# A change to a kernel

A Trainium2 kernel in raw Bass. Each change is traced through the code before it is run; then its result is given, and at the end why.

## The reference

~~~python
import numpy as np
import jax
import jax.numpy as jnp
def _softmax(x, axis=-1):
    return jax.nn.softmax(x, axis=axis)
def _gelu(x):
    return jax.nn.gelu(x, approximate=True)
def _silu(x):
    return jax.nn.silu(x)
def _sigmoid(x):
    return jax.nn.sigmoid(x)
def _layernorm(x, axis=-1, eps=1e-05):
    m = jnp.mean(x, axis=axis, keepdims=True)
    v = jnp.var(x, axis=axis, keepdims=True)
    return (x - m) / jnp.sqrt(v + eps)
def _scatter_add(tgt, idx, src, axis=0):
    return tgt.at[idx].add(src)
def _segment_sum(src, seg, n):
    return jax.ops.segment_sum(src, seg, n)
kernel_name = 'mk_adj_resnorm_d2_adj_r2_f3fcbd'
def setup_inputs(seed: int=0):
    np.random.seed(seed)
    _w = jnp.asarray
    def _rec_inputs():
        import jax
        import jax.numpy as jnp
        _gk = jax.random.key(seed)
        x = 7.22e-05 + 1 * jax.random.normal(jax.random.fold_in(_gk, 1), (16, 512, 128), jnp.float32)
        _a = jax.random.bernoulli(jax.random.fold_in(_gk, 2), 0.03125, (512, 512))
        _a = jnp.logical_or(_a, jnp.swapaxes(_a, -1, -2))
        _a = jnp.logical_or(_a, jnp.eye(512, dtype=bool))
        _af = _a.astype(jnp.float32)
        _af = _af * jax.random.uniform(jax.random.fold_in(_gk, 3), (512, 512), jnp.float32, 0.05, 0.000976562)
        adj = _af
        return (x, adj)
    x, adj = _rec_inputs()
    def _L0_gnn_setup():
        import jax, jax.numpy as jnp
        import numpy as np
        N_STEPS = 8
        SPATIAL_SCALE = 1.0
        key = jax.random.key(seed)
        ks = jax.random.split(key, 6)
        B, N, D = (32, 512, 128)
        x = jax.random.normal(ks[0], (B, N, D), dtype=jnp.float32)
        adj_mx = jax.random.uniform(ks[1], (N, N), dtype=jnp.float32) / N
        alpha_train = jnp.ones((N,), dtype=jnp.float32)
        w = jnp.eye(D, dtype=jnp.float32) + 0.01 * jax.random.normal(ks[2], (D, D), dtype=jnp.float32)
        d = jax.random.uniform(ks[3], (D,), dtype=jnp.float32)
        fc_in_w = jax.random.normal(ks[4], (D, D), dtype=jnp.float32) * (1.0 / np.sqrt(D))
        fc_in_b = jnp.zeros((D,), dtype=jnp.float32)
        return {'x': x, 'adj_mx': adj_mx, 'alpha_train': alpha_train, 'w': w, 'd': d, 'fc_in_w': fc_in_w, 'fc_in_b': fc_in_b, 'vt': 0}
    _L0_gnn_all = _L0_gnn_setup()
    _L0_gnn_in = {k: v for k, v in _L0_gnn_all.items() if k in ('alpha_train', 'w', 'd', 'fc_in_w', 'fc_in_b')}
    del _L0_gnn_all
    def _L1_gnn_setup():
        import jax, jax.numpy as jnp
        import numpy as np
        B, N, D_IN, HID, D_OUT = (64, 512, 128, 128, 128)
        key = jax.random.key(seed)
        kf, ka, kw1, kw2 = jax.random.split(key, 4)
        features = jax.random.normal(kf, (B, N, D_IN), dtype=jnp.float32)
        A = jax.random.uniform(ka, (N, N), dtype=jnp.float32)
        A = 0.5 * (A + A.T)
        lim1 = float(np.sqrt(6.0 / (D_IN + HID)))
        lim2 = float(np.sqrt(6.0 / (HID + D_OUT)))
        W1 = jax.random.uniform(kw1, (D_IN, HID), minval=-lim1, maxval=lim1, dtype=jnp.float32)
        b1 = jnp.zeros((HID,), jnp.float32)
        W2 = jax.random.uniform(kw2, (HID, D_OUT), minval=-lim2, maxval=lim2, dtype=jnp.float32)
        b2 = jnp.zeros((D_OUT,), jnp.float32)
        return {'features': features, 'A': A, 'W1': W1, 'b1': b1, 'W2': W2, 'b2': b2}
    _L1_gnn_all = _L1_gnn_setup()
    _L1_gnn_in = {k: v for k, v in _L1_gnn_all.items() if k in ('W1', 'b1', 'W2', 'b2')}
    del _L1_gnn_all
    return {'x': x, 'adj': adj, 'L0_gnn_alpha_train': _L0_gnn_in['alpha_train'], 'L0_gnn_w': _L0_gnn_in['w'], 'L0_gnn_d': _L0_gnn_in['d'], 'L0_gnn_fc_in_w': _L0_gnn_in['fc_in_w'], 'L0_gnn_fc_in_b': _L0_gnn_in['fc_in_b'], 'L1_gnn_W1': _L1_gnn_in['W1'], 'L1_gnn_b1': _L1_gnn_in['b1'], 'L1_gnn_W2': _L1_gnn_in['W2'], 'L1_gnn_b2': _L1_gnn_in['b2']}
def reference(x, adj, L0_gnn_alpha_train, L0_gnn_w, L0_gnn_d, L0_gnn_fc_in_w, L0_gnn_fc_in_b, L1_gnn_W1, L1_gnn_b1, L1_gnn_W2, L1_gnn_b2):
    import jax
    import jax.numpy as jnp
    def _L0_gnn_ref(x, adj_mx, alpha_train, w, d, fc_in_w, fc_in_b, vt):
        import jax, jax.numpy as jnp
        import numpy as np
        N_STEPS = 8
        SPATIAL_SCALE = 1.0
        x0 = jax.lax.stop_gradient(x)
        h = jnp.einsum('bnd,ed->bne', x, fc_in_w) + fc_in_b
        alph = jax.nn.sigmoid(alpha_train)[:, None]
        d_clamped = jnp.clip(d, 0.0, 1.0)
        w_eff = w * d_clamped @ w.T
        dt = jnp.float32(SPATIAL_SCALE / N_STEPS)
        def euler_step(h, _):
            ax = jnp.einsum('nm,bmd->bnd', adj_mx, h)
            f = alph * 0.5 * (ax - h) + h @ w_eff - h + x0
            return (h + dt * f, None)
        h, _ = jax.lax.scan(euler_step, h, None, length=N_STEPS)
        return h
    def _L1_gnn_ref(features, A, W1, b1, W2, b2):
        import jax, jax.numpy as jnp
        import numpy as np
        B, N, D_IN, HID, D_OUT = (64, 512, 128, 128, 128)
        deg = jnp.sum(A, axis=0) + jnp.sum(A, axis=1) - jnp.diagonal(A)
        d_inv_sqrt = jnp.where(deg > 0, jax.lax.rsqrt(deg), 0.0)
        L = jnp.diag(deg) - A
        L_norm = d_inv_sqrt[:, None] * L * d_inv_sqrt[None, :]
        _, U = jnp.linalg.eigh(L_norm)
        agg = jnp.einsum('mn,bnd->bmd', U.T, features)
        h = jax.nn.relu(agg @ W1 + b1)
        out = h @ W2 + b2
        return jnp.einsum('nm,bmd->bnd', U, out)
    x = _layernorm(x + _L0_gnn_ref(x, adj, L0_gnn_alpha_train, L0_gnn_w, L0_gnn_d, L0_gnn_fc_in_w, L0_gnn_fc_in_b, 0), axis=-1)
    x = _layernorm(x + _L1_gnn_ref(x, adj, L1_gnn_W1, L1_gnn_b1, L1_gnn_W2, L1_gnn_b2), axis=-1)
    return x
_drawn_inputs = setup_inputs
def setup_inputs(seed=0):
    import zlib
    import numpy as np
    out = dict(_drawn_inputs(seed))
    spreads = {'L0_gnn_alpha_train': (1.0, 0.2),
     'L0_gnn_fc_in_b': (0.0, 0.1),
     'L1_gnn_b1': (0.0, 0.1),
     'L1_gnn_b2': (0.0, 0.1)}
    factors = {}
    for name, (base, spread) in spreads.items():
        noise = np.random.default_rng([zlib.crc32(name.encode()), seed]).standard_normal(out[name].shape)
        drawn = base * np.exp(spread * noise) if base else spread * noise
        out[name] = jnp.asarray(drawn.astype(out[name].dtype))
    for name, factor in factors.items():
        out[name] = (out[name] * factor).astype(out[name].dtype)
    return out
~~~

## The kernel

This version passes the check below. Parts that the changes do not touch are left out, as marked.

~~~python
import math
import numpy as np
import concourse.bass as bass
from concourse import mybir
from contextlib import ExitStack
F32 = mybir.dt.float32
ALU = mybir.AluOpType
ACT = mybir.ActivationFunctionType
AX = mybir.AxisListType
P = 128
N = 512
T = N // P
# ... lines 13 to 15 left out
STEPS = 8
BINOMIAL = [[math.comb(n, i) for i in range(STEPS + 1)] for n in range(STEPS + 1)]
DT = 1.0 / STEPS
LEAF = 16
# ... lines 20 to 29 left out
PANEL = 16
# ... lines 31 to 59 left out
        self.eng, self.sem, self.n = eng, sem, 0
# ... lines 61 to 63 left out
    def post(self, ins):
        ins.then_inc(self.sem, 1)
        self.n += 1
    def sync(self):
        self.eng.wait_ge(self.sem, self.n)
    def mark(self, ins):
        self.post(ins)
        return self.n
    def wait(self, number):
        self.eng.wait_ge(self.sem, number)
    def restart(self):
        self.sync()
        self.eng.sem_clear(self.sem)
        self.n = 0
# ... lines 78 to 82 left out
def eig_gnn(nc, x, adj, alpha, w, d, fcw, fcb, W1, b1, W2, b2, consts, out, stop=99):
    ctx = ExitStack()
    with ctx:
        def sb(name, shape):
            return ctx.enter_context(nc.sbuf_tensor(name, shape, F32))
        def sem(name):
            return ctx.enter_context(nc.semaphore(name))
        ps = [ctx.enter_context(nc.psum_tensor(f"ps{i}", [P, N], F32)) for i in range(8)]
        ident = sb("ident", [P, P + 1])
        iota = sb("iota", [P, N])
        G = sb("G", [P, STEPS, P])
# ... lines 94 to 98 left out
        lower = sb("lower", [P, P])
        before = sb("before", [P, T, N])
        notafter = sb("notafter", [P, T, N])
        ones = sb("ones", [P, P])
# ... lines 103 to 106 left out
        dcol = sb("dcol", [P, 1])
# ... lines 108 to 117 left out
        cI = sb("cI", [P, P])
        sparks = sb("sparks", [P, P])
        swap = sb("swap", [2 * PANEL, 2 * PANEL])
        A = sb("A", [P, T, N])
        AsT = sb("AsT", [P, T, N])
        UR = sb("UR", [P, 2 * T * N])
# ... lines 124 to 129 stand in the diff
        erow = sb("erow", [P, N + 2])
        am = sb("am", [P, N + 8])
        qrow = sb("qrow", [P, N])
        small = sb("small", [P, 64])
# ... lines 134 to 155 left out
        c4 = sb("c4", [P, 16, T])
        tables_loaded = sem("tables_loaded")
        adj_loaded = sem("adj_loaded")
        weights_loaded = sem("weights_loaded")
# ... lines 160 to 166 left out
        degrees_ready = sem("degrees_ready")
        degree_roots_ready = sem("degree_roots_ready")
        inverse_roots_ready = sem("inverse_roots_ready")
        inverse_roots_row_ready = sem("inverse_roots_row_ready")
# ... lines 171 to 181 stand in the diff
        y_ready = sem("y_ready")
        cy_ready = sem("cy_ready")
        z_ready = sem("z_ready")
        s_ready = sem("s_ready")
        panel_ready = sem("panel_ready")
        panel_copied = sem("panel_copied")
        panel_added = sem("panel_added")
# ... lines 189 to 220 left out
        gate_ready = sem("gate_ready")
        scaled_adj_ready = sem("scaled_adj_ready")
        leaf_vectors_ready = sem("leaf_vectors_ready")
        constants_ready = sem("constants_ready")
        euler_ready = sem("euler_ready")
        euler_stored = sem("euler_stored")
        powers_ready = sem("powers_ready")
        offsets_ready = sem("offsets_ready")
        offsets_scaled = sem("offsets_scaled")
        terms_ready = sem("terms_ready")
# ... lines 231 to 305 left out
        def while_leaves_left(eng, more, ready, sweep, after=None):
# ... lines 307 to 309 left out
            with eng.Fori(0, CHUNKS):
                eng.reg_load(left, more[0:1, 0:1].bitcast(mybir.dt.int32))
                with eng.If_ne(left, 0):
                    with eng.Fori(0, SWEEPS):
                        sweep()
                    if after:
# ... lines 316 to 325 stand in the diff
        mats = [A, Vt]
        def tiles_on(k):
            return slice((k + 1) // P, T)
        def window_of(k):
            tp = (k + 1) // P
            return tp, T - tp, (k + 1) % P
        def panels():
            for kb in range(PANEL, N - 1, PANEL):
                tp, n_on, pp = window_of(kb)
                if kb + 3 + n_on < N - 1:
                    yield kb, tp, n_on
        first_pair, current = [0] * N, [0] * N
        for i, (kb, tp, n_on) in enumerate(panels()):
# ... lines 339 to 341 left out
        def panel_stage(k):
            kb = k - k % PANEL
            if kb in panel_at and k - kb < 3 + panel_at[kb][2]:
                return (kb, k - kb) + panel_at[kb]
            return None
# ... lines 347 to 353 stand in the diff
        ones_chain = h[:, 2, 3 * N:3 * N + 36].rearrange("p (t v) -> p t v", t=T)
        offset_cols, binomials, offsets = (h[:, 2, 3 * N + 40 + 12 * i:3 * N + 49 + 12 * i] for i in range(3))
        offset_rows = h[0:STEPS + 1, 2, 3 * N + P:3 * N + 2 * P]
        ones_rows = h[0:STEPS + 1, 3, 3 * N:4 * N]
        offset_field = sib[:, 0:T, :]
        terms = [G[:, i, :] for i in range(STEPS)] + [fcwT[:, :]]
# ... lines 360 to 366 left out
        def _(sp):
            sp.dma_start(m1[:, :, :], adj.rearrange("(j p) n -> p j n", p=P)).then_inc(adj_loaded, 16)
            sp.dma_start(ident[:, :], consts["c_ident"]).then_inc(tables_loaded, 16)
            sp.dma_start(lower[:, :], consts["c_lower"]).then_inc(tables_loaded, 16)
            sp.dma_start(al4[:, :], alpha.rearrange("(j p) -> p j", p=P), allow_slow_non_contiguous=True).then_inc(alpha_loaded, 16)
            for dst, src in ((dcol, d), (b1col, b1), (fcbcol, fcb)):
                sp.dma_start(dst[:, :], src.rearrange("(p o) -> p o", o=1)).then_inc(weights_loaded, 16)
# ... lines 374 to 411 left out
        def _(pe):
# ... lines 413 to 432 left out
            def euler():
# ... lines 434 to 515 left out
                for grp in range(4):
# ... lines 517 to 537 left out
                    for third in (2, 1, 0):
                        for m in range(T):
                            pe.wait_ge(euler_stored, n if m == 0 else n - 1)
# ... lines 541 to 548 left out
                            for i in range(4):
                                for r in range(STEP3):
                                    last = nc.tensor.matmul(ps[6 + n % 2][:, tile(i)], Zt[r][i][:, tile(m)], terms[STEP3 * third + r],
                                                            start=(third == 2 and r == 0), stop=(r == STEP3 - 1 and (third == 2 or i == 3)))
                                if i < 3:
                                    yield
# ... lines 555 to 560 stand in the diff
                tp, n_on, pp = window_of(k)
                first, npend = first_pair[k], k - first_pair[k]
                final = k == N - 2
# ... lines 564 to 613 stand in the diff
                    if step == 0 and adds_done:
                        pe.wait_ge(panel_added, adds_done)
                    if step < 2:
                        if step == 1:
                            pe.wait_ge(panel_copied, 2 * index + 1)
# ... lines 619 to 627 stand in the diff
                        if step == 2:
                            pe.wait_ge(panel_copied, 2 * index + 2)
                        else:
                            pe.wait_ge(panel_added, adds_done)
# ... lines 632 to 639 stand in the diff
            nc.tensor.matmul(ps[0][:, 0:1], ident[:, 0:1].broadcast_to([P, P]), small[:, 40:41], start=True, stop=True)
            for j in range(T):
                at = slice(max(j * P, 1), (j + 1) * P)
# ... lines 643 to 646 left out
            def count_left():
                take(pe, left_ready)
                nc.tensor.matmul(ps[0][0:1, 0:1], qs[:, 8:9], ones[0:NL, 0:1], start=True, stop=True).then_inc(left_summed, 1)
# ... lines 650 to 658 left out
            for li, b in enumerate(LEVELS):
                final = b == N
# ... lines 661 to 793 left out
        def _(pool):
            nc.gpsimd.memset(UR[:, :], 0.0).then_inc(pairs_zeroed, 1)
# ... lines 796 to 799 left out
            for j in range(STEPS + 1):
                nc.gpsimd.memset(binomials[:, j:j + 1], float(BINOMIAL[STEPS][j]))
            pool.wait_ge(tables_loaded, 16 * 2)
            ts(cI[:, :], ident[:, 0:P], (1.0 - DT) / DT, None, ALU.mult)
# ... lines 804 to 829 stand in the diff
            pool.wait_ge(tridiagonal_ready, 1)
            z(nc.gpsimd.tensor_copy(Vt[:, :, :], pairs[:, :, :, 0]))
            z.restart()
            nc.gpsimd.tensor_copy(U, Vt[:, :, :]).then_inc(vectors_packed, 1)
            cos_r, nsin_r = rots[:, 1, :], rots[:, 2, :]
            over_rows = lambda v: v.unsqueeze(1).broadcast_to([NL, LEAF, LEAF])
            def products():
# ... lines 837 to 856 left out
        def _(act):
# ... lines 858 to 868 left out
            def euler():
# ... lines 870 to 928 left out
                for grp in range(4):
                    cols = slice(grp * N, (grp + 1) * N)
                    for i in range(4):
                        for r in range(STEP3):
# ... lines 933 to 935 left out
                            nc.scalar.activation(Zt[r][i], ps[6 + n % 2][:, :], ACT.Copy).then_inc(euler_stored, 1)
                            n += 1
                            yield
                    for third in (2, 1, 0):
                        for m in range(T):
# ... lines 941 to 943 left out
                            nc.scalar.activation(middle[:, m, :] if third == 1 else h[:, m, cols], ps[6 + n % 2][:, :],
                                                 ACT.Copy).then_inc(euler_stored, 1)
                            n += 1
# ... lines 947 to 957 stand in the diff
                    kb, step, index, t0, n0 = stage
                    if step < 2 + n0:
# ... lines 960 to 970 stand in the diff
            if stop <= 2:
                return
            def sweep():
                take(act, shift_square_ready)
                nc.scalar.activation(qs[:, 1:2], qs[:, 0:1], ACT.Sqrt).then_inc(shift_root_ready, 1)
                take(act, pair_square_ready)
                nc.scalar.activation(qs[:, 3:4], qs[:, 2:3], ACT.Sqrt).then_inc(pair_root_ready, 1)
                take(act, sweep_squares_ready)
                nc.scalar.activation(roots[:, 1, :, :], roots[:, 0, :, :], ACT.Sqrt).then_inc(sweep_roots_ready, 1)
# ... lines 980 to 986 left out
            for li, b in enumerate(LEVELS):
                act.wait_ge(z_squares_ready, li + 1)
                nc.scalar.activation(rows[9][:, 1:N + 1], rows[4][:, 1:N + 1], ACT.Sqrt).then_inc(z_roots_ready, 1)
# ... lines 990 to 1028 left out
        def _(dve):
# ... lines 1030 to 1073 left out
            dve.wait_ge(pairs_zeroed, 1)
            dve.wait_ge(constants_ready, 1)
            h_.post(nc.vector.tensor_copy(small[:, 40:41], A[:, 0, 0:1]))
            h_.post(nc.vector.tensor_copy(column_of(0, slice(1, T), 1), A[:, 1:T, 0]))
# ... lines 1078 to 1114 stand in the diff
                    if step < 2 + n0:
                        state["panel"] += 1
                    if step >= 3:
                        j = t0 + step - 3
                        dve.wait_ge(panel_ready, state["panel"] - (1 if step < 2 + n0 else 0))
                        tt(mats[1 - current[k]][:, j, kb:N], mats[current[k]][:, j, kb:N], ps[5][:, kb:N], ALU.add).then_inc(panel_added, 1)
# ... lines 1121 to 1215 stand in the diff
                    op0=ALU.mult, op1=ALU.add).then_inc(x_ready, 1)
            for k in range(N - 1):
                if k == 2:
                    a4, na4 = c4[:, 14, :], c4[:, 15, :]
# ... lines 1220 to 1223 left out
                    ts(na4, a4, -1.0, None, ALU.mult).then_inc(gate_ready, 1)
# ... lines 1225 to 1228 left out
            for j in range(T):
                first = max(j * P, 1)
# ... lines 1231 to 1924 left out
~~~

## The check

Each version is built for the chip and then run in the instruction-level simulator with its race detector on. The run must end, and the outputs must be finite and agree with the reference within bounds. A version can fail by a data race, a semaphore race, a deadlock, NaN or inf, wrong values, a read of memory that it has not written, or a refusal by the build. The simulator fills memory that was never written with NaN and refuses most reads of bytes that still belong to an earlier tile. The race detector takes semaphore waits and drains, with what follows from them, as order. Queue order serves between TensorE's matmuls and transposes, except in the row-tile case below; on another engine it does not order a compute instruction's write after an earlier compute instruction's read, whatever the distance. It also counts as data races, when nothing orders them, two engines on one PSUM bank and 32-partition quadrant, reads included; two matmuls from different row tiles of one tiling mode into one bank and quadrant; and two Pool instructions in which different Q7 cores both read or both write the same 16 partitions, the cores being counted from each operand's start partition. A wait on an engine's compute instruction covers its earlier compute instructions. Most reads of SBUF or PSUM bytes last written under another tensor's name are refused, padding included.

## Change 1, to the kernel above

~~~diff
--- before.py
+++ after.py
@@ -124,6 +124,7 @@
         U = UR[:, 0:T * N].rearrange("p (t n) -> p t n", t=T)
         m3 = UR[:, T * N:2 * T * N].rearrange("p (t n) -> p t n", t=T)
         pairs = UR[:, :].rearrange("p (t n s) -> p t n s", t=T, s=2)
+        flat = UR[:, :].rearrange("p (t m) -> p t m", t=T)
         m1 = sb("m1", [P, T, N])
         m2 = sb("m2", [P, T, N])
         drow = sb("drow", [P, N])
@@ -171,11 +172,18 @@
         pairs_zeroed = sem("pairs_zeroed")
         x_ready = sem("x_ready")
         row_ready = sem("row_ready")
-        square_ready = sem("square_ready")
-        norm2_ready = sem("norm2_ready")
         root_ready = sem("root_ready")
         xm_ready = sem("xm_ready")
         r_ready = sem("r_ready")
+        e_ready = sem("e_ready")
+        signs_ready = sem("signs_ready")
+        invb_ready = sem("invb_ready")
+        mb_ready = sem("mb_ready")
+        t_ready = sem("t_ready")
+        beta_ready = sem("beta_ready")
+        u1_ready = sem("u1_ready")
+        u_ready = sem("u_ready")
+        y_done = sem("y_done")
         y0_ready = sem("y0_ready")
         dots_ready = sem("dots_ready")
         pivot_row_ready = sem("pivot_row_ready")
@@ -316,10 +324,10 @@
                         after()
                     take(eng, ready)
         NOTE = small[:, 23:24]
-        S0, RN, Q, RQ, HRQ, RB, SG, GT, SGB, INVB, BETA, U1, TMP, K2, SQ, CPART, HAL, CORR1 = (small[:, i:i + 1] for i in range(18))
-        NA = small[:, 30:32]
-        N2, AL = NA[:, 0:1], NA[:, 1:2]
-        corr, y, z, ucN, tcol, y0, acorr = (c4[:, i, :] for i in range(7))
+        S0, RN, Q, RQ, HK, RB, SG, GT, GZ, INVB, NINVB, U1, TMP, P0, BETAQ, RB0, HAL = (small[:, i:i + 1] for i in range(17))
+        NA, CY = small[:, 44:49], small[:, 50:52]
+        XN, N2, AL = (NA[:, i:i + 1] for i in (2, 3, 4))
+        corr, y, z, ucN, tcol, y0, acorr, yq = (c4[:, i, :] for i in range(8))
         MB, SPART = small[:, 32:33], small[:, 33:34]
         scratch = [junk[:, :], eye[:, :, :].rearrange("p a b -> p (a b)"), leafsel[:, :], iota[:, :]]
         panel_rows = [junk_a[0:2 * PANEL, :], qrow[0:2 * PANEL, :]]
@@ -347,7 +355,7 @@
         def column_of(k, tiles, s):
             return pairs[:, tiles, k, s]
         def euler_units(k):
-            return (0, 0) if k < 8 else (1, 0) if k < 2 * P else (1, 1)
+            return 1 if 8 <= k < 3 * P - 1 else 0
         Mrow, AH = before, notafter
         Mt, M2t, M3t = AsT, m1, m2
         powers = [ident[:, 0:P]] + [h[:, (i // 4), 3 * N + (i % 4) * P:3 * N + (i % 4 + 1) * P] for i in range(STEPS)]
@@ -555,6 +563,15 @@
                             last.then_inc(euler_ready, 1)
                             n += 1
                             yield
+            def reflected_product(k):
+                tp, n_on, pp = window_of(k)
+                pe.wait_ge(z_ready, k + 1)
+                if n_on >= 2:
+                    nc.tensor.matmul(ps[1][:, 0:1], ones[:, :], SPART, start=True, stop=True).then_inc(s_ready, 1)
+                else:
+                    pe.wait_ge(u_ready, k + 1)
+                    nc.tensor.matmul(ps[1][:, 0:1], pairs[:, tp, k, 1:2].broadcast_to([P, P]), pairs[:, tp, k, 0:1],
+                                     start=True, stop=True).then_inc(s_ready, 1)
             state = euler()
             adds_done = 0
             for k in range(N - 1):
@@ -564,50 +581,35 @@
                 x_of = lambda j: pairs[:, j, k, 1:2]
                 one = ident[:, pp:pp + 1]
                 over = lambda col: col.broadcast_to([P, P])
+                def pivot_row():
+                    if npend:
+                        pe.wait_ge(r_ready, k)
+                        nc.tensor.matmul(ps[4][:, 0:2 * npend], over(one), flat[:, tp, 2 * first:2 * k],
+                                         start=True, stop=True).then_inc(pivot_row_ready, 1)
+                if n_on == 1:
+                    reflected_product(k - 1)
                 pe.wait_ge(x_ready, k + 1)
-                if n_on >= 3:
+                if n_on > 1:
                     for j in range(tp, T):
                         last = nc.tensor.transpose(ps[0][:, j * P:(j + 1) * P], over(x_of(j)), ident[:, 0:P])
                     last.then_inc(row_ready, 1)
-                if n_on >= 2:
-                    pe.wait_ge(square_ready, k + 1)
-                    nc.tensor.matmul(ps[1][:, 0:1], ones[:, :], SQ, start=True, stop=True)
-                else:
-                    nc.tensor.matmul(ps[1][:, 0:1], over(x_of(tp)), x_of(tp), start=True, stop=True)
-                nc.tensor.matmul(ps[1][:, 1:2], over(x_of(tp)), one, start=True, stop=True).then_inc(norm2_ready, 1)
-                if n_on < 3 and not final:
-                    if k and current[k] != current[k - 1]:
-                        pe.wait_ge(panel_added, adds_done)
-                    for i in range(n_on):
-                        for j in range(tp, T):
-                            last = nc.tensor.matmul(ps[3][:, i:i + 1], mats[current[k]][:, j, (tp + i) * P:(tp + i + 1) * P], x_of(j),
-                                                    start=(j == tp), stop=(j == T - 1))
-                    last.then_inc(y0_ready, 1)
+                    if k:
+                        reflected_product(k - 1)
                 pe.wait_ge(xm_ready, k + 1)
-                if k:
-                    pe.wait_ge(r_ready, k)
+                pe.wait_ge(e_ready, k + 1)
                 for j in range(tp, T):
-                    last = nc.tensor.matmul(ps[2][:, 0:2 * npend + 2].rearrange("p (l s) -> p l s", s=2), over(x_of(j)),
-                                            pairs[:, j, first:k + 1, ::-1], start=(j == tp), stop=(j == T - 1))
+                    last = nc.tensor.matmul(ps[2][:, 0:2 * npend + 3], over(x_of(j)), flat[:, j, 2 * first:2 * k + 3],
+                                            start=(j == tp), stop=(j == T - 1))
                 last.then_inc(dots_ready, 1)
-                if npend:
-                    nc.tensor.matmul(ps[4][:, 0:2 * npend].rearrange("p (l s) -> p l s", s=2), over(one),
-                                     pairs[:, tp, first:k, ::-1], start=True, stop=True).then_inc(pivot_row_ready, 1)
-                for _ in range(euler_units(k)[0]):
+                if n_on == 1:
+                    if not final:
+                        if current[k] != current[k - 1]:
+                            pe.wait_ge(panel_added, adds_done)
+                        nc.tensor.matmul(ps[3][:, 0:1], mats[current[k]][:, tp, tp * P:(tp + 1) * P], x_of(tp),
+                                         start=True, stop=True).then_inc(y0_ready, 1)
+                    pivot_row()
+                for _ in range(euler_units(k)):
                     next(state, None)
-                if final:
-                    break
-                pe.wait_ge(y_ready, k + 1)
-                if n_on >= 2:
-                    nc.tensor.matmul(ps[3][:, 8:9], ones[:, :], CPART, start=True, stop=True)
-                else:
-                    nc.tensor.matmul(ps[3][:, 8:9], over(y[:, 0:1]), x_of(tp), start=True, stop=True)
-                nc.tensor.matmul(ps[3][:, 9:10], over(y[:, 0:1]), one, start=True, stop=True).then_inc(cy_ready, 1)
-                pe.wait_ge(z_ready, k + 1)
-                if n_on >= 2:
-                    nc.tensor.matmul(ps[4][:, 0:1], ones[:, :], SPART, start=True, stop=True).then_inc(s_ready, 1)
-                else:
-                    nc.tensor.matmul(ps[4][:, 0:1], over(z[:, 0:1]), pairs[:, tp, k, 0:1], start=True, stop=True).then_inc(s_ready, 1)
                 stage = panel_stage(k)
                 if stage:
                     kb, step, index, t0, n0 = stage
@@ -619,9 +621,10 @@
                             nc.tensor.matmul(ps[5][0:2 * PANEL, kb:N], swap[:, :], panel_rows[0][:, kb:N],
                                              start=True, stop=True).then_inc(panel_ready, 1)
                         else:
+                            pe.wait_ge(r_ready, k)
                             for j in range(t0, T):
                                 last = nc.tensor.transpose(ps[5][0:2 * PANEL, j * P:(j + 1) * P],
-                                                           pairs[:, j, kb - PANEL:kb, :].rearrange("p l s -> p (l s)"), ident[:, 0:P])
+                                                           flat[:, j, 2 * (kb - PANEL):2 * kb], ident[:, 0:P])
                             last.then_inc(panel_ready, 1)
                     elif step < 2 + n0:
                         j = t0 + step - 2
@@ -632,8 +635,16 @@
                         nc.tensor.matmul(ps[5][:, kb:N], panel_rows[0][:, j * P:(j + 1) * P], panel_rows[1][:, kb:N],
                                          start=True, stop=True).then_inc(panel_ready, 1)
                         adds_done += 1
-                for _ in range(euler_units(k)[1]):
-                    next(state, None)
+                if final:
+                    break
+                if n_on > 1:
+                    pe.wait_ge(y_ready, k + 1)
+                    nc.tensor.matmul(ps[3][:, 8:10], ones[:, :], CY, start=True, stop=True).then_inc(cy_ready, 1)
+                    pivot_row()
+                else:
+                    pe.wait_ge(y_done, k + 1)
+                    nc.tensor.matmul(ps[3][:, 8:10], over(y[:, 0:1]), flat[:, tp, 2 * k + 1:2 * k + 3],
+                                     start=True, stop=True).then_inc(cy_ready, 1)
             for _ in state:
                 pass
             pe.wait_ge(diagonal_ready, 1)
@@ -804,26 +815,47 @@
             nc.gpsimd.tensor_copy(swap[:, :].rearrange("p (l s) -> p l s", s=2),
                                   ident[0:2 * PANEL, 0:2 * PANEL].rearrange("p (l s) -> p l s", s=2)[:, :, ::-1])
             ts(sparks[:, :], ident[:, 0:P], SPARK, None, ALU.mult).then_inc(constants_ready, 1)
-            pool.wait_ge(weights_loaded, 16 * 8)
-            ts(dcol[:, :], dcol[:, :], 0.0, 1.0, ALU.max, ALU.min).then_inc(constants_ready, 1)
-            pool.wait_ge(gate_ready, 1)
-            for j in range(T):
-                z.post(ts(Mrow[:, j, :], m1[:, j, :], c4[:, 14, j:j + 1], None, ALU.mult))
-            z.sync()
-            for j in range(T):
-                z.post(ts(offset_field[:, j, :], ident[:, 0:P], c4[:, 15, j:j + 1], None, ALU.mult))
-            z.sync()
-            for j in range(T):
-                mine = slice(j * P, (j + 1) * P)
-                last = tt(Mrow[:, j, mine], Mrow[:, j, mine], offset_field[:, j, :], ALU.add)
-            last.then_inc(scaled_adj_ready, 1)
-            pool.wait_ge(euler_stored, 16)
-            tt(offset_cols, offset_cols, binomials, ALU.mult).then_inc(offsets_scaled, 1)
-            for j in range(STEPS - 1, -1, -1):
-                for i in range(STEPS - j):
-                    z(ts(cI[:, :], powers[i], DT * BINOMIAL[i + j][j], None, ALU.mult))
-                    z(tt(terms[j], terms[j], cI[:, :], ALU.add))
-            nc.gpsimd.tensor_copy(small[:, 41:42], ones[:, 0:1]).then_inc(terms_ready, 1)
+            def preparations():
+                pool.wait_ge(weights_loaded, 16 * 8)
+                ts(dcol[:, :], dcol[:, :], 0.0, 1.0, ALU.max, ALU.min).then_inc(constants_ready, 1)
+                pool.wait_ge(gate_ready, 1)
+                yield
+                for j in range(T):
+                    mine = slice(j * P, (j + 1) * P)
+                    z.post(ts(Mrow[:, j, :], m1[:, j, :], c4[:, 14, j:j + 1], None, ALU.mult))
+                    z(ts(offset_field[:, j, :], ident[:, 0:P], c4[:, 15, j:j + 1], None, ALU.mult))
+                    last = tt(Mrow[:, j, mine], Mrow[:, j, mine], offset_field[:, j, :], ALU.add)
+                    if j == T - 1:
+                        last.then_inc(scaled_adj_ready, 1)
+                    yield
+                for _ in range(32):
+                    yield
+                pool.wait_ge(euler_stored, 16)
+                tt(offset_cols, offset_cols, binomials, ALU.mult).then_inc(offsets_scaled, 1)
+                for j in range(STEPS - 1, -1, -1):
+                    for i in range(STEPS - j):
+                        z(ts(cI[:, :], powers[i], DT * BINOMIAL[i + j][j], None, ALU.mult))
+                        z(tt(terms[j], terms[j], cI[:, :], ALU.add))
+                        yield
+                nc.gpsimd.tensor_copy(small[:, 41:42], ones[:, 0:1]).then_inc(terms_ready, 1)
+                yield
+            setup = preparations()
+            for k in range(N - 1):
+                pool.wait_ge(root_ready, 2 * k + 2)
+                z.post(ts(SG, AL, 0.0, 0.5, ALU.is_ge, ALU.subtract))
+                z.post(ts(GZ, XN, 0.0, 0.5, ALU.is_le, ALU.subtract))
+                ts(GT, XN, 0.0, None, ALU.is_gt)
+                z.sync()
+                tt(HAL, AL, SG, ALU.mult)
+                tt(P0, GZ, SG, ALU.mult).then_inc(signs_ready, 1)
+                if window_of(k)[1] > 1:
+                    pool.wait_ge(beta_ready, k + 1)
+                    z(tt(U1, AL, erow[:, k:k + 1], ALU.subtract))
+                    tt(U1, U1, GT, ALU.mult).then_inc(u1_ready, 1)
+                if k >= 4:
+                    next(setup, None)
+                if k % PANEL == PANEL - 1:
+                    z.restart()
             z.restart()
             if stop <= 2:
                 return
@@ -947,11 +979,54 @@
                             yield
             state = euler()
             panel_inputs = 0
+            act.wait_ge(pairs_zeroed, 1)
+            act.wait_ge(tables_loaded, 16 * 2)
+            nc.scalar.activation(flat[:, 0, 2:3], ident[:, 1:2], ACT.Copy).then_inc(e_ready, 1)
             for k in range(N - 1):
-                act.wait_ge(norm2_ready, k + 1)
-                nc.scalar.activation(S0, ps[1][:, 0:1], ACT.Sqrt).then_inc(root_ready, 1)
-                nc.scalar.activation(NA, ps[1][:, 0:2], ACT.Copy).then_inc(root_ready, 1)
-                for _ in range(euler_units(k)[0]):
+                tp, n_on, pp = window_of(k)
+                first, npend = first_pair[k], k - first_pair[k]
+                final = k == N - 2
+                below = lower[:, pp:pp + 1]
+                if n_on > 1:
+                    act.wait_ge(x_ready, k + 1)
+                    nc.scalar.activation(column_of(k, slice(tp + 1, T), 0), column_of(k, slice(tp + 1, T), 1), ACT.Copy)
+                    nc.scalar.activation(pairs[:, tp, k, 0:1], pairs[:, tp, k, 1:2], ACT.Copy, scale=below).then_inc(xm_ready, 1)
+                if not final:
+                    nt, _, npp = window_of(k + 1)
+                    nc.scalar.activation(flat[:, nt, 2 * k + 4:2 * k + 5], ident[:, npp:npp + 1], ACT.Copy).then_inc(e_ready, 1)
+                act.wait_ge(dots_ready, k + 1)
+                nc.scalar.activation(S0, ps[2][:, 2 * npend + 1:2 * npend + 2], ACT.Sqrt).then_inc(root_ready, 1)
+                if npend:
+                    nc.scalar.activation(NA, ps[2][:, 2 * npend - 2:2 * npend + 3], ACT.Copy).then_inc(root_ready, 1)
+                else:
+                    nc.scalar.activation(NA[:, 2:5], ps[2][:, 0:3], ACT.Copy).then_inc(root_ready, 1)
+                if k and window_of(k - 1)[0] != tp:
+                    nc.scalar.activation(pairs[:, tp - 1, k, 0:1], ident[:, 0:1], ACT.Copy, scale=0.0)
+                if not final:
+                    after = (k + 2) % P
+                    act.wait_ge(invb_ready, k + 1)
+                    if n_on > 1:
+                        act.wait_ge(xm_ready, k + 1)
+                        nc.scalar.activation(ucN[:, 0:n_on], column_of(k, slice(tp, T), 0), ACT.Copy, scale=RQ)
+                    nc.scalar.activation(MB, below, ACT.Copy, scale=INVB).then_inc(mb_ready, 1)
+                    act.wait_ge(mb_ready, k + 1)
+                    act.wait_ge(y_done, k + 1)
+                    if n_on > 1:
+                        nc.scalar.activation(yq[:, 0:n_on], y[:, 0:n_on], ACT.Copy, scale=RQ)
+                    if after:
+                        if n_on > 1:
+                            nc.scalar.activation(tcol[:, 1:n_on], y[:, 1:n_on], ACT.Copy, scale=INVB)
+                        nc.scalar.activation(tcol[:, 0:1], y[:, 0:1], ACT.Identity, scale=MB,
+                                             bias=sparks[:, after:after + 1]).then_inc(t_ready, 1)
+                    else:
+                        if n_on > 2:
+                            nc.scalar.activation(tcol[:, 2:n_on], y[:, 2:n_on], ACT.Copy, scale=INVB)
+                        nc.scalar.activation(tcol[:, 1:2], y[:, 1:2], ACT.Identity, scale=INVB,
+                                             bias=sparks[:, 0:1]).then_inc(t_ready, 1)
+                    act.wait_ge(u1_ready, k + 1)
+                    nc.scalar.activation(pairs[:, tp, k, 0:1], ident[:, pp:pp + 1], ACT.Identity, scale=U1,
+                                         bias=pairs[:, tp, k, 0:1]).then_inc(u_ready, 1)
+                for _ in range(euler_units(k)):
                     next(state, None)
                 stage = panel_stage(k)
                 if stage:
@@ -960,11 +1035,8 @@
                         panel_inputs += 1
                     if step < 2:
                         act.wait_ge(panel_ready, panel_inputs)
-                        nc.scalar.activation(panel_rows[step][:, kb if step else t0 * P:N], ps[5][0:2 * PANEL, kb if step else t0 * P:N], ACT.Copy).then_inc(panel_copied, 1)
-                if k == N - 2:
-                    break
-                for _ in range(euler_units(k)[1]):
-                    next(state, None)
+                        nc.scalar.activation(panel_rows[step][:, kb if step else t0 * P:N], ps[5][0:2 * PANEL, kb if step else t0 * P:N],
+                                             ACT.Copy).then_inc(panel_copied, 1)
             for _ in state:
                 pass
             layernorm_scalar(0)
@@ -1078,37 +1150,54 @@
             stt(out=pairs[:, 0, 0, 1:2], in0=A[:, 0, 0:1], scalar=lower[:, 0:1], in1=sparks[:, 1:2],
                 op0=ALU.mult, op1=ALU.add).then_inc(x_ready, 1)
             def corrections(out, tiles, n_on, first, npend, bank, space):
-                wide_pairs = pairs[:, tiles, first:first + npend, :].rearrange("p t l s -> p t (l s)")
+                swapped = bank[:, 0:2 * npend].rearrange("p (l s) -> p l s", s=2)[:, :, ::-1]
                 if n_on == 1:
-                    return h_.mark(stt(out=space[:, 0:2 * npend], in0=wide_pairs[:, 0, :], scalar=1.0, in1=bank[:, 0:2 * npend],
+                    return h_.mark(stt(out=space[:, 0:2 * npend].rearrange("p (l s) -> p l s", s=2),
+                                       in0=pairs[:, T - 1, first:first + npend, :], scalar=1.0, in1=swapped,
                                        op0=ALU.mult, op1=ALU.mult, accum_out=out[:, 0:1]))
-                mine = space[:, 0:n_on * 2 * npend].rearrange("p (t l) -> p t l", t=n_on)
-                h_(tt(mine, wide_pairs, bank[:, 0:2 * npend].unsqueeze(1).broadcast_to([P, n_on, 2 * npend]), ALU.mult))
-                return h_.mark(nc.vector.tensor_reduce(out[:, 0:n_on], mine, AX.X, ALU.add))
-            narrow_from = next(k for k in range(N) if window_of(k)[1] < 3)
+                mine = space[:, 0:n_on * 2 * npend]
+                h_(tt(mine.rearrange("p (t l s) -> p t l s", t=n_on, s=2), pairs[:, tiles, first:first + npend, :],
+                      swapped.unsqueeze(1).broadcast_to([P, n_on, npend, 2]), ALU.mult))
+                return h_.mark(nc.vector.tensor_reduce(out[:, 0:n_on], mine.rearrange("p (t l) -> p t l", t=n_on), AX.X, ALU.add))
+            def next_reflected(k):
+                tp, n_on, pp = window_of(k)
+                on, here = slice(tp, T), slice(0, n_on)
+                first, npend = first_pair[k], k - first_pair[k]
+                mat = mats[current[k]]
+                a1 = AH[:, on, k]
+                if npend:
+                    dve.wait_ge(pivot_row_ready, k)
+                    h_.wait(corrections(acorr, on, n_on, first, npend, ps[4], am[:, 192:384]))
+                    h_(tt(a1, mat[:, on, k + 1], acorr[:, here], ALU.add))
+                else:
+                    h_(nc.vector.tensor_copy(a1, mat[:, on, k + 1]))
+                if k == N - 2:
+                    return
+                if n_on == 1:
+                    h_.post(stt(out=z[:, here], in0=a1, scalar=erow[:, k:k + 1], in1=y[:, here], op0=ALU.mult, op1=ALU.subtract))
+                else:
+                    dve.wait_ge(t_ready, k + 1)
+                    h_(stt(out=column_of(k, on, 1), in0=a1, scalar=BETAQ, in1=yq[:, here], op0=ALU.mult, op1=ALU.subtract))
+                    dve.wait_ge(u_ready, k + 1)
+                    stt(out=am[:, 508:508 + n_on], in0=column_of(k, on, 1), scalar=1.0, in1=column_of(k, on, 0),
+                        op0=ALU.mult, op1=ALU.mult, accum_out=SPART).then_inc(z_ready, 1)
+            narrow_from = next(k for k in range(N) if window_of(k)[1] == 1)
             state = {"panel": 0, "added": 0}
             def householder(k):
                 tp, n_on, pp = window_of(k)
                 on, here = slice(tp, T), slice(0, n_on)
                 first, npend = first_pair[k], k - first_pair[k]
                 mat = mats[current[k]]
+                wide_now = n_on > 1
                 final = k == N - 2
                 x_now, u_now = column_of(k, on, 1), column_of(k, on, 0)
                 beta = erow[:, k:k + 1]
                 below = lower[:, pp:pp + 1]
                 dve.wait_ge(x_ready, k + 1)
-                if n_on >= 2:
-                    stt(out=am[:, 500:500 + n_on], in0=x_now, scalar=1.0, in1=x_now,
-                        op0=ALU.mult, op1=ALU.mult, accum_out=SQ).then_inc(square_ready, 1)
-                if k:
-                    tb, nb, _ = window_of(k - 1)
-                    dve.wait_ge(s_ready, k)
-                    h_(ts(K2, ps[4][:, 0:1], HRQ, None, ALU.mult))
-                    h_(stt(out=z[:, 0:nb], in0=column_of(k - 1, slice(tb, T), 0), scalar=K2, in1=z[:, 0:nb], op0=ALU.mult, op1=ALU.add))
-                    ts(column_of(k - 1, slice(tb, T), 1), z[:, 0:nb], RQ, None, ALU.mult).then_inc(r_ready, 1)
-                if n_on > 1:
-                    h_.post(nc.vector.tensor_copy(column_of(k, slice(tp + 1, T), 0), column_of(k, slice(tp + 1, T), 1)))
-                tt(pairs[:, tp, k, 0:1], pairs[:, tp, k, 1:2], below, ALU.mult).then_inc(xm_ready, 1)
+                if not wide_now:
+                    tt(u_now, x_now, below, ALU.mult).then_inc(xm_ready, 1)
+                if k and window_of(k - 1)[1] > 1:
+                    next_reflected(k - 1)
                 stage = panel_stage(k)
                 if stage:
                     kb, step, index, t0, n0 = stage
@@ -1121,95 +1210,79 @@
                         state["added"] += 1
                 if k and current[k] != current[k - 1]:
                     dve.wait_ge(panel_added, state["added"])
-                if n_on >= 3:
+                if wide_now:
                     w = slice(k + 1, N)
                     dve.wait_ge(row_ready, k + 1)
                     for i in range(n_on):
                         h_.post(stt(out=scratch[i][:, w], in0=mat[:, tp + i, w], scalar=1.0, in1=ps[0][:, w],
                                     op0=ALU.mult, op1=ALU.mult, accum_out=y0[:, i:i + 1]))
-                    has_y0 = h_.n
+                if k:
+                    dve.wait_ge(s_ready, k)
+                    has_hk = h_.mark(ts(HK, ps[1][:, 0:1], RQ, -0.5, ALU.mult, ALU.mult))
                 dve.wait_ge(root_ready, 2 * k + 1)
-                inverse = h_.mark(nc.vector.reciprocal(RB, S0))
+                inverse = h_.mark(nc.vector.reciprocal(RB0, S0))
                 dve.wait_ge(root_ready, 2 * k + 2)
-                has_sign = h_.mark(ts(SG, AL, 0.0, 0.5, ALU.is_ge, ALU.subtract))
+                if k:
+                    tb, nb, _ = window_of(k - 1)
+                    h_.wait(has_hk)
+                    has_fix = h_.mark(stt(out=ps[2][:, 2 * npend - 1:2 * npend], in0=NA[:, 0:1], scalar=HK, in1=NA[:, 1:2],
+                                          op0=ALU.mult, op1=ALU.add))
+                    if nb == 1:
+                        dve.wait_ge(u_ready, k)
+                    stt(out=column_of(k - 1, slice(tb, T), 1), in0=column_of(k - 1, slice(tb, T), 0), scalar=HK,
+                        in1=column_of(k - 1, slice(tb, T), 1), op0=ALU.mult, op1=ALU.add).then_inc(r_ready, 1)
                 h_.wait(inverse)
-                h_.post(stt(out=RN, in0=N2, scalar=RB, in1=S0, op0=ALU.mult, op1=ALU.add))
-                h_.wait(has_sign)
-                has_rn = h_.mark(tt(HAL, AL, SG, ALU.mult))
+                has_rn = h_.mark(stt(out=RN, in0=N2, scalar=RB0, in1=S0, op0=ALU.mult, op1=ALU.add))
+                if npend and not final:
+                    dve.wait_ge(r_ready, k)
+                    h_.wait(has_fix)
+                    has_corr = corrections(corr, on, n_on, first, npend, ps[2], am[:, 0:192])
+                dve.wait_ge(signs_ready, k + 1)
                 h_.wait(has_rn)
                 has_q = h_.mark(stt(out=Q, in0=RN, scalar=HAL, in1=N2, op0=ALU.mult, op1=ALU.add))
                 has_rb = h_.mark(nc.vector.reciprocal(RB, RN))
+                if not final:
+                    if not wide_now:
+                        dve.wait_ge(y0_ready, k + 1 - narrow_from)
+                    source = y0[:, here] if wide_now else ps[3][:, here]
+                    if npend:
+                        h_.wait(has_corr)
+                        tt(y[:, here], source, corr[:, here], ALU.add).then_inc(y_done, 1)
+                    else:
+                        h_.sync()
+                        nc.vector.tensor_copy(y[:, here], source).then_inc(y_done, 1)
                 h_.wait(has_q)
                 has_rq = h_.mark(nc.vector.reciprocal(RQ, Q))
-                dve.wait_ge(dots_ready, k + 1)
-                if not final:
-                    if npend:
-                        has_corr = corrections(corr, on, n_on, first, npend, ps[2], am[:, 0:192])
-                    if n_on < 3:
-                        dve.wait_ge(y0_ready, k + 1 - narrow_from)
-                    source = y0[:, here] if n_on >= 3 else ps[3][:, here]
-                    if npend:
-                        h_.wait(has_corr)
-                        got_y = tt(y[:, here], source, corr[:, here], ALU.add)
-                    else:
-                        h_.sync()
-                        got_y = nc.vector.tensor_copy(y[:, here], source)
-                    if n_on == 1:
-                        got_y.then_inc(y_ready, 1)
-                    else:
-                        h_(got_y)
-                        stt(out=am[:, 504:504 + n_on], in0=y[:, here], scalar=1.0, in1=x_now,
-                            op0=ALU.mult, op1=ALU.mult, accum_out=CPART).then_inc(y_ready, 1)
-                h_(ts(GT, ps[2][:, 2 * npend + 1:2 * npend + 2], 0.0, None, ALU.is_gt))
-                has_f = h_.mark(ts(SGB, GT, -8.0, 4.0, ALU.mult, ALU.add))
-                if not final:
+                if wide_now:
+                    dve.wait_ge(y_done, k + 1)
+                    h_.post(tt(CY[:, 1:2], y[:, 0:1], ident[:, pp:pp + 1], ALU.mult))
+                    stt(out=am[:, 504:504 + n_on], in0=y[:, here], scalar=1.0, in1=x_now,
+                        op0=ALU.mult, op1=ALU.mult, accum_out=CY[:, 0:1]).then_inc(y_ready, 1)
+                h_.wait(has_rb)
+                stt(out=INVB, in0=P0, scalar=8.0, in1=RB, op0=ALU.mult, op1=ALU.mult).then_inc(invb_ready, 1)
+                h_.post(stt(out=NINVB, in0=P0, scalar=-8.0, in1=RB, op0=ALU.mult, op1=ALU.mult))
+                if wide_now:
+                    ts(beta, RN, P0, 2.0, ALU.mult, ALU.mult).then_inc(beta_ready, 1)
+                    dve.wait_ge(beta_ready, k + 1)
                     h_.wait(has_rq)
-                    dve.wait_ge(xm_ready, k + 1)
-                    h_.post(ts(ucN[:, here], u_now, RQ, -1.0, ALU.mult, ALU.mult))
-                    h_.post(ts(HRQ, RQ, -0.5, None, ALU.mult))
-                h_.wait(has_f)
-                h_(tt(SGB, SGB, SG, ALU.mult))
-                has_invb = h_.mark(tt(INVB, SGB, RB, ALU.mult))
-                has_beta = h_.mark(ts(beta, RN, SGB, 0.25, ALU.mult, ALU.mult))
-                if not final:
-                    h_.wait(has_invb)
-                    has_mb = h_.mark(ts(MB, below, INVB, None, ALU.mult))
-                    h_.wait(has_beta)
-                    has_u1 = h_.mark(stt(out=U1, in0=AL, scalar=beta, in1=GT, op0=ALU.subtract, op1=ALU.mult))
-                    after = (k + 2) % P
-                    if n_on == 1:
-                        dve.wait_ge(y_ready, k + 1)
-                    if after:
-                        h_.wait(has_mb)
-                        h_.post(stt(out=tcol[:, 0:1], in0=y[:, 0:1], scalar=MB, in1=sparks[:, after:after + 1], op0=ALU.mult, op1=ALU.add))
-                        if n_on > 1:
-                            h_.post(ts(tcol[:, 1:n_on], y[:, 1:n_on], INVB, None, ALU.mult))
-                    else:
-                        h_.post(stt(out=tcol[:, 1:2], in0=y[:, 1:2], scalar=INVB, in1=sparks[:, 0:1], op0=ALU.mult, op1=ALU.add))
-                        if n_on > 2:
-                            h_.post(ts(tcol[:, 2:n_on], y[:, 2:n_on], INVB, None, ALU.mult))
-                    h_.wait(has_u1)
-                    has_u = h_.mark(stt(out=pairs[:, tp, k, 0:1], in0=ident[:, pp:pp + 1], scalar=U1, in1=pairs[:, tp, k, 0:1],
-                                        op0=ALU.mult, op1=ALU.add))
-                a1 = AH[:, on, k]
-                if npend:
-                    dve.wait_ge(pivot_row_ready, k)
-                    h_.wait(corrections(acorr, on, n_on, first, npend, ps[4], am[:, 192:384]))
-                    has_a1 = h_.mark(tt(a1, mat[:, on, k + 1], acorr[:, here], ALU.add))
+                    h_.post(tt(BETAQ, beta, RQ, ALU.mult))
                 else:
-                    has_a1 = h_.mark(nc.vector.tensor_copy(a1, mat[:, on, k + 1]))
+                    h_(ts(beta, RN, P0, 2.0, ALU.mult, ALU.mult))
+                    if not final:
+                        dve.wait_ge(xm_ready, k + 1)
+                        h_.post(ts(ucN[:, here], u_now, RQ, None, ALU.mult))
+                        stt(out=U1, in0=AL, scalar=beta, in1=GT, op0=ALU.subtract, op1=ALU.mult).then_inc(u1_ready, 1)
+                    dve.wait_ge(y_done, k + 1) if not final else None
+                    next_reflected(k)
                 if final:
                     return
+                dve.wait_ge(cy_ready, k + 1)
                 h_.sync()
-                got_z = stt(out=z[:, here], in0=a1, scalar=beta, in1=y[:, here], op0=ALU.mult, op1=ALU.subtract)
-                if n_on == 1:
-                    got_z.then_inc(z_ready, 1)
-                else:
-                    h_(got_z)
-                    stt(out=am[:, 508:508 + n_on], in0=z[:, here], scalar=1.0, in1=u_now,
-                        op0=ALU.mult, op1=ALU.mult, accum_out=SPART).then_inc(z_ready, 1)
-                dve.wait_ge(cy_ready, k + 1)
-                h_(stt(out=TMP, in0=INVB, scalar=ps[3][:, 8:9], in1=ps[3][:, 9:10], op0=ALU.mult, op1=ALU.subtract))
+                has_tmp = h_.mark(stt(out=TMP, in0=NINVB, scalar=ps[3][:, 8:9], in1=ps[3][:, 9:10], op0=ALU.mult, op1=ALU.add))
+                if not wide_now:
+                    ts(x_now, z[:, here], RQ, None, ALU.mult).then_inc(z_ready, 1)
+                dve.wait_ge(t_ready, k + 1)
+                h_.wait(has_tmp)
                 on_next = tiles_on(k + 1)
                 off = on_next.start - tp
                 stt(out=column_of(k + 1, on_next, 1), in0=ucN[:, off:n_on], scalar=TMP, in1=tcol[:, off:n_on],
~~~

### Trace

1. Hunks in order.
- `flat` is a view of `UR`, index 2l for u_l and 2l+1 for x_l.
- Semaphores: two removed, nine added (`e_ready`, `signs_ready`, `invb_ready`, `mb_ready`, `t_ready`, `beta_ready`, `u1_ready`, `u_ready`, `y_done`).
- `small` relabelled: 0:17, `NA` at 44:49, `CY` at 50:52; `yq` is `c4[:, 7, :]`.
- `euler_units` becomes one unit for 8 <= k < 383.
- PE: `reflected_product` in ps[1], dots of 2*npend+3 columns in ps[2], cy in ps[3], `pivot_row` in ps[4], panels moved before cy.
- Pool: preparations become a generator; signs and U1 are added per k.
- ACT: masked copy, e column, roots, scaled columns and the u update.
- DVE: `next_reflected`, reordered `householder`.

2. Dots columns. At k=0, `flat[:, j, 0:3]` is u_0, x_0, e, and `NA[:, 2:5]` takes all three: XN, N2, AL. At k=5 with first=0, columns 0..12 are read; NA takes 8..12: u_4·x, unfinished r_4·x, masked x·x, x·x, e·x. S0 takes column 11. The names match. No k>0 in the printed scheme gives npend=0: the panel rule moves the matrix at kb+3+n_on, past kb. Hence `2 * npend - 1` is never negative.

3. Who writes e? ACT writes `flat[:, 0, 2:3]` first, and `flat[:, nt, 2 * k + 4...]` at each k, so step k has k+1 increments for `pe.wait_ge(e_ready, k + 1)`. At k=510 the count is 1+510=511, which is met. Other tiles hold the Pool zeros, covered by `act.wait_ge(pairs_zeroed, 1)` and the DVE wait of the same name. The last column is 1022, inside 1024.

4. Does the e residue harm later u? In the same tile it is overwritten by masked x, after the previous dots (ACT waited `dots_ready` k). At k=127, 255 and 383 e stands in tile tp-1; `scale=0.0` clears it after dots. One remains: pair 511, tile 3, holding e for row 511, where zeros stood before. Pool copies `pairs[:, :, :, 0]` into Vt and U with column 511 included. Whether the back-transformation gives column 511 a weight is decided in lines left out. This stays an open risk, not a finding.

5. Algebra. `P0 = GZ * SG` is -SG/2 when XN>0 and SG/2 otherwise, so 8·P0 equals the old SGB; beta = 2·RN·P0 equals RN·SGB/4. NINVB with positive ucN: u·RQ·(-invb·c + y_p) equals the old -u·RQ·(invb·c - y_p). Reflected: r' = a1·beta·RQ - y·RQ, s' = r'·u, HK = -s'·RQ/2, r = r' + HK·u, the old formula with RQ moved in. The dot against unfinished r is mended by NA0·HK+NA1 in ps[2]. `swapped` restores the old order for both banks. Four-dimensional operands have three free dims, and only one tensor input is PSUM.

6. PSUM orders.
- ps[0]: PE rewrites after x_ready k+1, which DVE raises past its row reads.
- ps[1]: PE rewrites after z_ready, raised past the HK read.
- ps[2]: ACT's two reads precede root_ready 2k+2; DVE writes the fix after it. PE's next dots follow x_ready.
- ps[3]: narrow cy waits y_done, attached to the instruction that reads ps[3].
- ps[4]: PE, wide or narrow, has waited z_ready k, past `acorr`.

7. SBUF hazards on one engine. ACT reads u in the ucN activation, then overwrites `pairs[:, tp, k, 0:1]`. Queue order would not do, but `act.wait_ge(mb_ready, k + 1)` waits on a later ACT instruction and covers the read. MB itself: its read at k-1 raises t_ready, DVE takes it, then x_ready brings ACT the order. DVE overwrites x_now in `next_reflected` after cy_ready and t_ready; its own CY read is before y_ready, hence before cy_ready. ACT's mask reads precede invb and t_ready. RQ is issued before INVB, so invb_ready covers it for ACT. BETAQ is posted and the a1 sync precedes its use. y rewritten at k+1 follows t_ready, past yq and tcol.

8. Pool hazards. GT is unposted, yet U1 reads it: `pool.wait_ge(beta_ready, k + 1)` comes from DVE that waited signs_ready, a Pool instruction after GT. SG rewritten at k+1 follows root_ready, which depends on DVE past signs_ready. NA rewritten by ACT: Pool's AL read in U1 is covered by u1_ready. `z.restart` at k%16==15 syncs first, and only Pool uses that counter.

9. Mixed incrementers. u1_ready is raised by Pool for k<=382, by DVE after; DVE has waited u_ready 383 before its first raise. xm_ready is raised by ACT to 383, then DVE; ACT's raise is known to DVE through t_ready. beta_ready and y_ready are waited on only in wide steps, where they are raised.

10. Switch at k=382/383. after = 384%128 = 0, n_on=2: only `tcol[:, 1:2]` is written and off=1 reads only it. At 383 PE runs `reflected_product(382)` before x_ready, with SPART from DVE's `next_reflected(382)`; that needs pivot_row 382, u_ready 383 and t_ready 383, none of which needs PE's step 383. First narrow y0 wait is 1. Final: pivot_row_ready 510 against increments for k=1..510, exact.

11. Deadlock by panels and Euler. PE panel step 0 waits r_ready k, raised by DVE right after roots. Step 1 needs ACT's copy of the previous k, which needs U1 and PE's panel transposes of that k, but no PE work after them. ACT's Euler unit stands after u_ready, and DVE, Pool and ACT reach it from dots alone in wide steps. Narrow steps have no units.

12. Preparations. next() begins at k=4; tiles follow at k=5..8, so scaled_adj_ready falls in Pool's step 8, reachable while PE is inside its unit of step 8. The 32 empty yields take k=9..40; at k=41 Pool waits euler_stored 16, with up to 33 ACT units done through k=40. The 36 products run k=41..76, terms_ready at k=77. A PE unit waiting for terms before step 77 would hang, since Pool's next root needs PE. First use comes after the left-out preamble plus at least 12 group units; the preamble's length is left out. Nothing printed contradicts it.

13. Weighing. No printed line yields a race or a missed count. The riskiest new access is ACT's in-place u update, closed by `act.wait_ge(mb_ready, k + 1)`. Open are the e left in column 511 (wrong values) and the pace of terms_ready (deadlock), both resting on unseen lines. The forecast is a pass, with moderate confidence.

Verdict before the run: it passes the check (chance of passing: 66 in 100).

### Result

The version gave wrong values.

~~~text
output 0 (16, 512, 128): relative error 3.880e-02 (under 2e-2 is asked for); farthest at (11, 259, 55): -0.5576574802398682 for -0.09515269845724106
~~~

## Trying a fix

Step 4 leaves this as its open risk. At k = 509 the e write fills column 1022, pair 511's u slot. Likely the left-out back-transformation reflects on it, giving output 0's error of 3.880e-02. ACT must clear it after the dots of k = 510, before `root_ready`, which orders Pool's copy.

~~~diff
--- before.py
+++ after.py
@@ -996,4 +996,6 @@
                     nc.scalar.activation(flat[:, nt, 2 * k + 4:2 * k + 5], ident[:, npp:npp + 1], ACT.Copy).then_inc(e_ready, 1)
                 act.wait_ge(dots_ready, k + 1)
+                if final:
+                    nc.scalar.activation(pairs[:, T - 1, N - 1, 0:1], ident[:, 0:1], ACT.Copy, scale=0.0)
                 nc.scalar.activation(S0, ps[2][:, 2 * npend + 1:2 * npend + 2], ACT.Sqrt).then_inc(root_ready, 1)
                 if npend:
~~~

The clear follows PE's last read of e through `dots_ready` 511. Pool's wait for `root_ready` 1022 covers it before both copies, so U and Vt again get a zero column 511. No semaphore count changes and no memory is added. The remaining risk is that the wrong values come from another place, such as a left-out user of the relabelled `small` or `c4` columns; the printed algebra gives no second fault. Chance of passing: 85 in 100.

The patched version passed the check.

The pass confirms that the e left in pair 511 caused the wrong values. That the left-out back-transformation reflects on it stays a guess, marked "Likely". The patch cures the fault; the patched version was not run on a chip. It keeps the whole change and gives up only one small ACT activation ahead of the `final` step's roots. The clear could also stand after them, with its own increment for Pool to wait on.

## Why change 1 failed

The deciding rule comes from the code: scratch put into a zeroed slot must be cleared before a later read of the whole array whose user relies on that zero. Before the change, `nc.gpsimd.memset(UR[:, :], 0.0)` protected that slot, since the loop `for k in range(N - 1)` ends at 510 and forms no vector for pair 511. It is plain data flow, so a chip would likely give wrong values too (not run).

The trace in hindsight. Step 4 reached the exact place: "One remains: pair 511, tile 3, holding e for row 511, where zeros stood before." It then filed this as "an open risk, not a finding", and step 13 forecast a pass. That left open, with no printed support, that the later code might ignore column 511.

The printed code weighed against this. `pairs[:, :, :, 0]` is copied whole, with no bound at N - 1. The version before the change left that column at the memset's zero. The change itself clears the same kind of residue at tile changes, a sign that zeros there may matter. A known change of data handed to the next stage outweighed the absence of any printed line making it harmless.

The recounts in steps 3 and 12 hold: `e_ready` ends at 511, and `terms_ready` falls at k=77. The second risk named, the pace of `terms_ready`, stands unchanged in the patched version, which ended its run, so it caused no deadlock there.

To carry over. When a change parks a temporary column one slot ahead in an array that a later stage reads whole, follow the last loop trip and check that the slot beyond the final item is restored to the value it had before, with the later reader ordered after the restore, or that nothing later depends on that slot.
